# A synchronised DMA round trip between the internal row buffer and the weight region at the head of the SP queue

A Trainium2 kernel in raw Bass, reviewed for correctness before it was run.

## The reference

~~~python
import numpy as np
import jax
import jax.numpy as jnp
def _softmax(x, axis=-1):
    return jax.nn.softmax(x, axis=axis)
def _gelu(x):
    return jax.nn.gelu(x, approximate=True)
def _silu(x):
    return jax.nn.silu(x)
def _sigmoid(x):
    return jax.nn.sigmoid(x)
def _layernorm(x, axis=-1, eps=1e-05):
    m = jnp.mean(x, axis=axis, keepdims=True)
    v = jnp.var(x, axis=axis, keepdims=True)
    return (x - m) / jnp.sqrt(v + eps)
def _scatter_add(tgt, idx, src, axis=0):
    return tgt.at[idx].add(src)
def _segment_sum(src, seg, n):
    return jax.ops.segment_sum(src, seg, n)
kernel_name = 'mk_sandwich_d2_jaxref_r8_13e0ee'
def setup_inputs(seed: int=0):
    np.random.seed(seed)
    _w = jnp.asarray
    def _L0_attn_setup():
        import jax, jax.numpy as jnp
        import numpy as np
        import math
        D = 256
        H = 16
        HKV = 4
        HD = 128
        S = 32
        TOPK = 8
        RD = 32
        EPS = 1e-05
        def rms(x, w):
            var = jnp.mean(jnp.square(x), axis=-1, keepdims=True)
            return x * jax.lax.rsqrt(var + EPS) * w
        def hsa_forward(hidden_states, w_k, w_v, w_lmk, w_q_retr, w_q, w_o, g_chunk_norm, g_k_norm, g_pre_retr, g_q_retr, g_lmk, g_pre, g_q_norm):
            B, L, _ = hidden_states.shape
            residual = hidden_states
            x = rms(hidden_states, g_pre)
            C = L // S
            xc = rms(x, g_chunk_norm).reshape(B, C, S, D)
            k = (xc @ w_k.T).reshape(B, C, S, HKV, HD)
            v = (xc @ w_v.T).reshape(B, C, S, HKV, HD)
            k = rms(k, g_k_norm)
            landmarks = xc.mean(axis=2) @ w_lmk.T
            xr = rms(x, g_pre_retr)
            qr = rms(xr @ w_q_retr.T, g_q_retr)
            lmk = rms(landmarks, g_lmk)
            scores = jnp.einsum('bld,bcd->blc', qr, lmk) / math.sqrt(RD)
            pos = jnp.arange(L)[None, :, None]
            chunk_ends = (jnp.arange(C) + 1)[None, None, :] * S
            causal = pos >= chunk_ends
            scores = jnp.where(causal, scores, -jnp.inf)
            topk = min(TOPK, C)
            _, idx = jax.lax.top_k(scores, topk)
            idx = jnp.sort(idx, axis=-1)
            sel = jnp.take_along_axis(scores, idx, axis=-1)
            all_inf = jnp.all(sel == -jnp.inf, axis=-1, keepdims=True)
            sel = jnp.where(all_inf, 0.0, sel)
            rw = jax.nn.softmax(sel, axis=-1)
            rw = jnp.where(all_inf, 0.0, rw)
            q = (x @ w_q.T).reshape(B, L, H, HD)
            q = rms(q, g_q_norm)
            tok_idx = (idx[..., None] * S + jnp.arange(S)).reshape(B, L, topk * S)
            tok_idx = jnp.clip(tok_idx, 0, C * S - 1)
            kf = k.reshape(B, C * S, HKV, HD).transpose(0, 2, 1, 3)[:, None]
            vf = v.reshape(B, C * S, HKV, HD).transpose(0, 2, 1, 3)[:, None]
            ii = tok_idx[:, :, None, :, None]
            sel_k = jnp.take_along_axis(kf, ii, axis=3)
            sel_v = jnp.take_along_axis(vf, ii, axis=3)
            G = H // HKV
            qg = q.reshape(B, L, HKV, G, HD)
            att = jnp.einsum('blhgd,blhkd->blhgk', qg, sel_k) / math.sqrt(HD)
            att = att.reshape(B, L, HKV, G, topk, S)
            p = jax.nn.softmax(att, axis=-1)
            p = p * rw[:, :, None, None, :, None]
            sv = sel_v.reshape(B, L, HKV, topk, S, HD)
            out = jnp.einsum('blhgks,blhksd->blhgd', p, sv)
            out = out.reshape(B, L, H * HD) @ w_o.T
            return residual + out
        key = jax.random.key(seed)
        ks = jax.random.split(key, 8)
        std = 0.02
        f = lambda k, shp: jax.random.normal(k, shp, jnp.float32) * std
        return {'hidden_states': jax.random.normal(ks[0], (1, 128, D), jnp.float32), 'w_k': f(ks[1], (HKV * HD, D)), 'w_v': f(ks[2], (HKV * HD, D)), 'w_lmk': f(ks[3], (RD, D)), 'w_q_retr': f(ks[4], (RD, D)), 'w_q': f(ks[5], (H * HD, D)), 'w_o': f(ks[6], (D, H * HD)), 'g_chunk_norm': jnp.ones((D,), jnp.float32), 'g_k_norm': jnp.ones((HD,), jnp.float32), 'g_pre_retr': jnp.ones((D,), jnp.float32), 'g_q_retr': jnp.ones((RD,), jnp.float32), 'g_lmk': jnp.ones((RD,), jnp.float32), 'g_pre': jnp.ones((D,), jnp.float32), 'g_q_norm': jnp.ones((HD,), jnp.float32)}
    _L0_attn_in = _L0_attn_setup()
    def _L0_ffn_setup():
        import jax, jax.numpy as jnp
        import numpy as np
        SWIGLU_ALPHA = 1.702
        SWIGLU_LIMIT = 7.0
        B, S, H, E, K, I = (2, 256, 256, 32, 4, 128)
        key = jax.random.key(seed)
        ks = jax.random.split(key, 8)
        return {'hidden_states': jax.random.normal(ks[0], (B, S, H), jnp.float32), 'gate_w': jax.random.normal(ks[1], (E, H), jnp.float32) * 0.02, 'gate_b': jnp.zeros((E,), jnp.float32), 'w_gate': jax.random.normal(ks[2], (E, H, I), jnp.float32) * 0.02, 'b_gate': jnp.zeros((E, I), jnp.float32), 'w_up': jax.random.normal(ks[3], (E, H, I), jnp.float32) * 0.02, 'b_up': jnp.zeros((E, I), jnp.float32), 'w_down': jax.random.normal(ks[4], (E, I, H), jnp.float32) * 0.02, 'b_down': jnp.zeros((E, H), jnp.float32)}
    _L0_ffn_in = _L0_ffn_setup()
    def _L1_attn_setup():
        import jax, jax.numpy as jnp
        import numpy as np
        B, K, D = (4, 512, 256)
        key = jax.random.key(seed)
        k1, k2, k3 = jax.random.split(key, 3)
        x = jax.random.normal(k1, (B, K, D), dtype=jnp.float32)
        W = jax.random.normal(k2, (D, D), dtype=jnp.float32) / np.sqrt(D)
        b = jax.random.normal(k3, (D,), dtype=jnp.float32) * 0.02
        return {'x': x, 'W': W, 'b': b}
    _L1_attn_in = _L1_attn_setup()
    def _L1_ffn_setup():
        import jax, jax.numpy as jnp
        import numpy as np
        HIDDEN = 256
        INTER = 1024
        B, S = (4, 128)
        def _qmatmul(x, w_int8, scale):
            y = jnp.einsum('bsh,ho->bso', x, w_int8.astype(x.dtype))
            return y * scale
        key = jax.random.key(seed)
        ks = jax.random.split(key, 7)
        x = jax.random.normal(ks[0], (B, S, HIDDEN), dtype=jnp.float32)
        w_gate = jax.random.randint(ks[1], (HIDDEN, INTER), -128, 128, dtype=jnp.int32).astype(jnp.int8)
        w_up = jax.random.randint(ks[2], (HIDDEN, INTER), -128, 128, dtype=jnp.int32).astype(jnp.int8)
        w_down = jax.random.randint(ks[3], (INTER, HIDDEN), -128, 128, dtype=jnp.int32).astype(jnp.int8)
        s_gate = jax.random.uniform(ks[4], (INTER,), dtype=jnp.float32) * 0.02 + 0.001
        s_up = jax.random.uniform(ks[5], (INTER,), dtype=jnp.float32) * 0.02 + 0.001
        s_down = jax.random.uniform(ks[6], (HIDDEN,), dtype=jnp.float32) * 0.02 + 0.001
        return {'x': x, 'w_gate': w_gate, 'w_up': w_up, 'w_down': w_down, 's_gate': s_gate, 's_up': s_up, 's_down': s_down}
    _L1_ffn_in = _L1_ffn_setup()
    _d = {'L0_attn_hidden_states': _L0_attn_in['hidden_states'], 'L0_attn_w_k': _L0_attn_in['w_k'], 'L0_attn_w_v': _L0_attn_in['w_v'], 'L0_attn_w_lmk': _L0_attn_in['w_lmk'], 'L0_attn_w_q_retr': _L0_attn_in['w_q_retr'], 'L0_attn_w_q': _L0_attn_in['w_q'], 'L0_attn_w_o': _L0_attn_in['w_o'], 'L0_attn_g_chunk_norm': _L0_attn_in['g_chunk_norm'], 'L0_attn_g_k_norm': _L0_attn_in['g_k_norm'], 'L0_attn_g_pre_retr': _L0_attn_in['g_pre_retr'], 'L0_attn_g_q_retr': _L0_attn_in['g_q_retr'], 'L0_attn_g_lmk': _L0_attn_in['g_lmk'], 'L0_attn_g_pre': _L0_attn_in['g_pre'], 'L0_attn_g_q_norm': _L0_attn_in['g_q_norm'], 'L0_ffn_gate_w': _L0_ffn_in['gate_w'], 'L0_ffn_gate_b': _L0_ffn_in['gate_b'], 'L0_ffn_w_gate': _L0_ffn_in['w_gate'], 'L0_ffn_b_gate': _L0_ffn_in['b_gate'], 'L0_ffn_w_up': _L0_ffn_in['w_up'], 'L0_ffn_b_up': _L0_ffn_in['b_up'], 'L0_ffn_w_down': _L0_ffn_in['w_down'], 'L0_ffn_b_down': _L0_ffn_in['b_down'], 'L1_attn_W': _L1_attn_in['W'], 'L1_attn_b': _L1_attn_in['b'], 'L1_ffn_w_gate': _L1_ffn_in['w_gate'], 'L1_ffn_w_up': _L1_ffn_in['w_up'], 'L1_ffn_w_down': _L1_ffn_in['w_down'], 'L1_ffn_s_gate': _L1_ffn_in['s_gate'], 'L1_ffn_s_up': _L1_ffn_in['s_up'], 'L1_ffn_s_down': _L1_ffn_in['s_down']}
    _x0 = _d['L0_attn_hidden_states']
    _d['L0_attn_hidden_states'] = jax.random.normal(jax.random.fold_in(jax.random.key(seed), 1), (4, 256, 256), dtype=_x0.dtype)
    del _x0
    return _d
def reference(L0_attn_hidden_states, L0_attn_w_k, L0_attn_w_v, L0_attn_w_lmk, L0_attn_w_q_retr, L0_attn_w_q, L0_attn_w_o, L0_attn_g_chunk_norm, L0_attn_g_k_norm, L0_attn_g_pre_retr, L0_attn_g_q_retr, L0_attn_g_lmk, L0_attn_g_pre, L0_attn_g_q_norm, L0_ffn_gate_w, L0_ffn_gate_b, L0_ffn_w_gate, L0_ffn_b_gate, L0_ffn_w_up, L0_ffn_b_up, L0_ffn_w_down, L0_ffn_b_down, L1_attn_W, L1_attn_b, L1_ffn_w_gate, L1_ffn_w_up, L1_ffn_w_down, L1_ffn_s_gate, L1_ffn_s_up, L1_ffn_s_down):
    def _L0_attn_ref(hidden_states, w_k, w_v, w_lmk, w_q_retr, w_q, w_o, g_chunk_norm, g_k_norm, g_pre_retr, g_q_retr, g_lmk, g_pre, g_q_norm):
        import jax, jax.numpy as jnp
        import numpy as np
        import math
        D = 256
        H = 16
        HKV = 4
        HD = 128
        S = 32
        TOPK = 8
        RD = 32
        EPS = 1e-05
        def rms(x, w):
            var = jnp.mean(jnp.square(x), axis=-1, keepdims=True)
            return x * jax.lax.rsqrt(var + EPS) * w
        def hsa_forward(hidden_states, w_k, w_v, w_lmk, w_q_retr, w_q, w_o, g_chunk_norm, g_k_norm, g_pre_retr, g_q_retr, g_lmk, g_pre, g_q_norm):
            B, L, _ = hidden_states.shape
            residual = hidden_states
            x = rms(hidden_states, g_pre)
            C = L // S
            xc = rms(x, g_chunk_norm).reshape(B, C, S, D)
            k = (xc @ w_k.T).reshape(B, C, S, HKV, HD)
            v = (xc @ w_v.T).reshape(B, C, S, HKV, HD)
            k = rms(k, g_k_norm)
            landmarks = xc.mean(axis=2) @ w_lmk.T
            xr = rms(x, g_pre_retr)
            qr = rms(xr @ w_q_retr.T, g_q_retr)
            lmk = rms(landmarks, g_lmk)
            scores = jnp.einsum('bld,bcd->blc', qr, lmk) / math.sqrt(RD)
            pos = jnp.arange(L)[None, :, None]
            chunk_ends = (jnp.arange(C) + 1)[None, None, :] * S
            causal = pos >= chunk_ends
            scores = jnp.where(causal, scores, -jnp.inf)
            topk = min(TOPK, C)
            _, idx = jax.lax.top_k(scores, topk)
            idx = jnp.sort(idx, axis=-1)
            sel = jnp.take_along_axis(scores, idx, axis=-1)
            all_inf = jnp.all(sel == -jnp.inf, axis=-1, keepdims=True)
            sel = jnp.where(all_inf, 0.0, sel)
            rw = jax.nn.softmax(sel, axis=-1)
            rw = jnp.where(all_inf, 0.0, rw)
            q = (x @ w_q.T).reshape(B, L, H, HD)
            q = rms(q, g_q_norm)
            tok_idx = (idx[..., None] * S + jnp.arange(S)).reshape(B, L, topk * S)
            tok_idx = jnp.clip(tok_idx, 0, C * S - 1)
            kf = k.reshape(B, C * S, HKV, HD).transpose(0, 2, 1, 3)[:, None]
            vf = v.reshape(B, C * S, HKV, HD).transpose(0, 2, 1, 3)[:, None]
            ii = tok_idx[:, :, None, :, None]
            sel_k = jnp.take_along_axis(kf, ii, axis=3)
            sel_v = jnp.take_along_axis(vf, ii, axis=3)
            G = H // HKV
            qg = q.reshape(B, L, HKV, G, HD)
            att = jnp.einsum('blhgd,blhkd->blhgk', qg, sel_k) / math.sqrt(HD)
            att = att.reshape(B, L, HKV, G, topk, S)
            p = jax.nn.softmax(att, axis=-1)
            p = p * rw[:, :, None, None, :, None]
            sv = sel_v.reshape(B, L, HKV, topk, S, HD)
            out = jnp.einsum('blhgks,blhksd->blhgd', p, sv)
            out = out.reshape(B, L, H * HD) @ w_o.T
            return residual + out
        return hsa_forward(hidden_states, w_k, w_v, w_lmk, w_q_retr, w_q, w_o, g_chunk_norm, g_k_norm, g_pre_retr, g_q_retr, g_lmk, g_pre, g_q_norm)
    def _L0_ffn_ref(hidden_states, gate_w, gate_b, w_gate, b_gate, w_up, b_up, w_down, b_down):
        import jax, jax.numpy as jnp
        import numpy as np
        SWIGLU_ALPHA = 1.702
        SWIGLU_LIMIT = 7.0
        B, S, H, E, K, I = (2, 256, 256, 32, 4, 128)
        Bb, Ss, Hh = hidden_states.shape
        x = hidden_states.reshape(-1, Hh)
        logits = x @ gate_w.T + gate_b
        topk_logits, topk_idx = jax.lax.top_k(logits, K)
        topk_weight = jax.nn.softmax(topk_logits.astype(jnp.float32), axis=-1)
        flat_idx = topk_idx.reshape(-1)
        xs = jnp.repeat(x, K, axis=0)
        order = jnp.argsort(flat_idx)
        xt = xs[order]
        gid = flat_idx[order]
        group_sizes = jnp.bincount(flat_idx, length=E).astype(jnp.int32)
        gate = jax.lax.ragged_dot(xt, w_gate, group_sizes) + b_gate[gid]
        up = jax.lax.ragged_dot(xt, w_up, group_sizes) + b_up[gid]
        gate = jnp.minimum(gate, SWIGLU_LIMIT)
        up = jnp.clip(up, -SWIGLU_LIMIT, SWIGLU_LIMIT)
        glu = gate * jax.nn.sigmoid(SWIGLU_ALPHA * gate)
        activated = (up + 1.0) * glu
        outs = jax.lax.ragged_dot(activated, w_down, group_sizes) + b_down[gid]
        inv = jnp.argsort(order)
        outs = outs[inv].reshape(-1, K, Hh)
        y = jnp.sum(outs * topk_weight[..., None], axis=1).astype(x.dtype)
        return y.reshape(Bb, Ss, Hh)
    def _L1_attn_ref(x, W, b):
        import jax, jax.numpy as jnp
        import numpy as np
        B, K, D = (4, 512, 256)
        lam = jax.nn.sigmoid(jnp.einsum('bkd,ed->bke', x, W) + b)
        def step(s, inp):
            lam_t, u_t = inp
            s = lam_t * s + (1.0 - lam_t) * u_t
            return (s, s)
        s0 = jnp.zeros((x.shape[0], x.shape[2]), dtype=x.dtype)
        _, ys = jax.lax.scan(step, s0, (jnp.moveaxis(lam, 1, 0), jnp.moveaxis(x, 1, 0)))
        return jnp.moveaxis(ys, 0, 1)
    def _L1_ffn_ref(x, w_gate, w_up, w_down, s_gate, s_up, s_down):
        import jax, jax.numpy as jnp
        import numpy as np
        HIDDEN = 256
        INTER = 1024
        B, S = (4, 128)
        def _qmatmul(x, w_int8, scale):
            y = jnp.einsum('bsh,ho->bso', x, w_int8.astype(x.dtype))
            return y * scale
        gate = jax.nn.silu(_qmatmul(x, w_gate, s_gate))
        up = _qmatmul(x, w_up, s_up)
        fuse = gate * up
        return _qmatmul(fuse, w_down, s_down)
    x = L0_attn_hidden_states
    x = x + _layernorm(_L0_attn_ref(_layernorm(x, axis=-1), L0_attn_w_k, L0_attn_w_v, L0_attn_w_lmk, L0_attn_w_q_retr, L0_attn_w_q, L0_attn_w_o, L0_attn_g_chunk_norm, L0_attn_g_k_norm, L0_attn_g_pre_retr, L0_attn_g_q_retr, L0_attn_g_lmk, L0_attn_g_pre, L0_attn_g_q_norm), axis=-1)
    x = x + _layernorm(_L0_ffn_ref(_layernorm(x, axis=-1), L0_ffn_gate_w, L0_ffn_gate_b, L0_ffn_w_gate, L0_ffn_b_gate, L0_ffn_w_up, L0_ffn_b_up, L0_ffn_w_down, L0_ffn_b_down), axis=-1)
    x = x + _layernorm(_L1_attn_ref(_layernorm(x, axis=-1), L1_attn_W, L1_attn_b), axis=-1)
    x = x + _layernorm(_L1_ffn_ref(_layernorm(x, axis=-1), L1_ffn_w_gate, L1_ffn_w_up, L1_ffn_w_down, L1_ffn_s_gate, L1_ffn_s_up, L1_ffn_s_down), axis=-1)
    return x
_drawn_inputs = setup_inputs
def setup_inputs(seed=0):
    import zlib
    import numpy as np
    out = dict(_drawn_inputs(seed))
    spreads = {'L0_attn_g_chunk_norm': (1.0, 0.2),
     'L0_attn_g_k_norm': (1.0, 0.2),
     'L0_attn_g_pre_retr': (1.0, 0.6),
     'L0_attn_g_q_retr': (1.0, 0.6),
     'L0_attn_g_lmk': (1.0, 0.559),
     'L0_attn_g_pre': (1.0, 0.2),
     'L0_attn_g_q_norm': (1.0, 0.2),
     'L0_ffn_gate_b': (0.0, 0.1),
     'L0_ffn_b_gate': (0.0, 0.1),
     'L0_ffn_b_up': (0.0, 0.438),
     'L0_ffn_b_down': (0.0, 0.1)}
    factors = {'L1_attn_b': 8.0}
    for name, (base, spread) in spreads.items():
        noise = np.random.default_rng([zlib.crc32(name.encode()), seed]).standard_normal(out[name].shape)
        drawn = base * np.exp(spread * noise) if base else spread * noise
        out[name] = jnp.asarray(drawn.astype(out[name].dtype))
    for name, factor in factors.items():
        out[name] = (out[name] * factor).astype(out[name].dtype)
    return out
~~~

## The kernel before

This version passed the check below.

Parts that the change does not touch are left out, as marked.

~~~python
import functools
from contextlib import ExitStack
import concourse.bass as bass
from concourse import mybir
F32 = mybir.dt.float32
BF16 = mybir.dt.bfloat16
F16 = mybir.dt.float16
I8 = mybir.dt.int8
I32 = mybir.dt.int32
U32 = mybir.dt.uint32
F32R = mybir.dt.float32r
ALU = mybir.AluOpType
ACT = mybir.ActivationFunctionType
AX = mybir.AxisListType.X
P = 128
NT = 8
D = 256
HD = 128
H = 16
HKV = 4
G = H // HKV
E = 32
TILES = 63
EPS = 1e-5
ATTENTION = {
# ... lines 26 to 76 left out
LAST = """
# ... lines 78 to 93 left out
ON_DVE = ((3, 0), (4, 0), (5, 0), (6, 0), (6, 3), (7, 3))
# ... lines 95 to 121 left out
def program(nc, hs, wA, woT, cols, gpre, sdown, gateb, gl, gwT, wex, b3, WT, w8gu, w8d, cst, out):
    ctx = ExitStack()
    with ctx:
        base = {}
        def sb(name, shape, dt=F32):
            base[name] = nc.sbuf_base
            return ctx.enter_context(nc.sbuf_tensor(name, shape, dt))
# ... lines 129 to 131 left out
        def S(name):
            if name not in sems:
                sems[name] = ctx.enter_context(nc.semaphore(name))
# ... lines 135 to 137 left out
        ps = [ctx.enter_context(nc.psum_tensor(f"ps{i}", [P, 512], F32)) for i in range(8)]
        X = sb("X", [P, NT, D])
        Hh = sb("Hh", [P, NT, D])
        Y = sb("Y", [P, NT, D])
        xT = sb("xT", [P, 2, 1024])
        W = sb("W", [P, E * 768])
# ... lines 144 to 183 left out
        PT = W[:, 4864:5888].rearrange("p (a n) -> p a n", a=2)
# ... lines 185 to 188 left out
        V = [W[:, 16384 + 2048 * (t // 2) + 1024 + 512 * (t % 2):16384 + 2048 * (t // 2) + 1536 + 512 * (t % 2)] for t in range(8)]
# ... lines 190 to 209 left out
        RU = 5
# ... lines 211 to 224 left out
        OH = kh[:, 0, :].bitcast(BF16).rearrange("p (t k x) -> p t k x", t=8, k=4)
# ... lines 226 to 230 left out
        LO = [(Hh[:, g // 4, 64 * (g % 4):64 * (g % 4) + 64] if g < 28 else flat_lqs[:, 64 * (g - 28):64 * (g - 28) + 64]).bitcast(F16) for g in range(32)]
        n8 = sq[:, 0, 0:256].rearrange("p (x j) -> p x j", j=8)
        t3 = sq[:, 0, :].bitcast(BF16).rearrange("p (g x) -> p g x", x=32)
        TI = xT[:, 0, :].bitcast(F16).rearrange("p (g n) -> p g n", n=64)
        NX, NE, NY = 4, 3, 3
# ... lines 236 to 247 left out
        LM = W[:, 8192:10240].rearrange("p (k t) -> p k t", k=2)
        U = W[:, 10240:12288].rearrange("p (k t) -> p k t", k=2)
        SC = W[:, 12288:14336].rearrange("p (k t) -> p k t", k=2)
# ... lines 251 to 255 left out
        h2d = nc.dram_tensor("h2_rows", (1024, 256), F32, kind="Internal").ap()
        yd = nc.dram_tensor("y_rows", (TILES * 128, 256), F32, kind="Internal").ap()
# ... lines 258 to 262 left out
        NU = len(groups)
# ... lines 264 to 296 left out
        R = {"lqs": 1, "lmc": 2, "lmv": 3, "rrv": 4, "lmn": 5, "lmT": 6, "rscr": 7, "rsub": 8, "rw": 9,
             "lm": 1, "qrf": 2, "lmf": 4, "rsc": 5, "rep": 6, "lms": 1, "qrT": 3, "rexp": 4, "rl": 1, "rr": 2}
        T = {"wg1": 1, "tsel": 3, "ti": 4, "sel": 7, "tok": 8, "bg": 9, "his": 10, "posi": 11, "wgt": 12, "tself": 1, "inv": 2, "bgp": 3}
# ... lines 300 to 314 left out
        for j in range(TILES):
            for lag, name in ((0, "gather"), (2.5, "load"), (3, "mflip"), (3.55, "copy"), (4.5, "mup"), (4.6, "mgate"), (4.9, "lin"),
                              (5.6, "act1"), (5.9, "act2"), (6.4, "act3"), (7.3, "mdown")):
                moe.append((round(j + lag, 2), len(moe), name, j))
# ... lines 319 to 641 left out
        def scalar(ac):
# ... lines 643 to 700 left out
                    if u > 1:
                        ac.wait_ge(S("val"), nth["value", u - 2])
                    e.activation(PT[:, u % 2, :], ps[2 + u % 2][:, :], ACT.Copy).then_inc(S("pt"), 1)
                elif name == "o":
                    u = step[1]
                    b, un, n, pv = group(u)
                    v = un[0][0]
                    ac.wait_ge(S("val"), nth["value", u])
                    if b > 0:
                        ac.wait_ge(S("out"), max(nth["out", 2 * b - 2], nth["out", 2 * b - 1]))
                    else:
                        ac.wait_ge(S("b3"), 2)
                    hs = slice(4 * v, 4 * v + (8 if len(un) == 4 else 4))
                    if len(un) == 3:
                        e.activation(oT[:, 0, hs, 96:128], ps[4][:, 256:384].rearrange("p (h i) -> p h i", i=32), ACT.Copy)
                        to = oT[:, 1, hs, 0:64]
                    else:
                        to = oT[:, 0, hs, 32:96] if len(un) == 4 else oT[:, 1, hs, 64:128]
                    n = 512 if len(un) == 4 else 256
                    e.activation(to.rearrange("p h (c i) -> p c h i", c=2), ps[4][:, 0:n].rearrange("p (c h i) -> p c h i", c=2, i=32), ACT.Copy).then_inc(S("o"), 1)
                elif name == "c5e":
                    t = step[1]
                    if t == 7:
                        ac.wait_ge(S("h2"), nth["c4", t])
                        e.dma_start(h2d[t * 128:t * 128 + 128, :], Hh[:, t, :]).then_inc(S(f"d_h{t % 4}"), 16)
                    ac.wait_ge(S("h2f"), nth["c5", t])
                    e.activation(xT[:, :, t * 128:t * 128 + 128], ps[5][:, 0:256].rearrange("p (k q) -> p k q", k=2), ACT.Copy).then_inc(S("bank5"), 1)
            ac.wait_ge(S("t_dve"), T["wg1"])
            e.activation(wgt, wgt, ACT.Exp).then_inc(S("wg2"), 1)
            ac.wait_ge(S("d_w8"), 16)
            ac.wait_ge(S("out7"), 1)
            for c in range(8):
                e.activation(wg4f[:, 512 * c:512 * c + 512], w8[:, 512 * c:512 * c + 512], ACT.Copy).then_inc(S("w4"), 1)
            ac.wait_ge(S("d_w8d"), 16)
            for c in range(4):
                e.activation(wd4f[c // 2][:, 512 * (c % 2):512 * (c % 2) + 512], w8dn[:, 512 * c:512 * c + 512], ACT.Copy).then_inc(S("w4"), 1)
            for name, j in moe:
                if name == "load":
                    if j == 0:
                        ac.wait_ge(S("t_dve"), T["sel"])
                        ac.wait_ge(S("d_wex"), 7 * 16)
                        ac.wait_ge(S("t_dve"), T["his"])
                    if j > 1:
                        ac.wait_ge(S("up"), j - 1)
                    r = tile_regs(mybir.EngineType.Activation, j)
                    e.activation(sq[:, j % 2, :], W[:, bass.ds(r, 512)], ACT.Copy).then_inc(S("wl"), 1)
                elif name == "mgate":
                    g = eg[j % NE]
                    ac.wait_ge(S("ga"), j + 1)
                    e.activation(g[:, 256:384], g[:, 0:128], ACT.Sigmoid, scale=1.702).then_inc(S("sg"), 1)
                elif name == "mdown":
                    ac.wait_ge(S("dn"), j + 1)
                    if j >= NY:
                        ac.wait_ge(S(f"d_y{j % NY}"), 16 * (j // NY))
                    e.activation(yb[j % NY], ps[6 + j % 2][:, 0:256], ACT.Copy).then_inc(S("yc"), 1)
            for step in last:
                name, k = step[0], nth[step]
                if name == "first":
                    t = step[1]
                    ac.wait_ge(S("t_dve"), T["wgt"])
                    if t < 2:
                        ac.wait_ge(S(f"d_c{t}_0"), 16)
                    else:
                        ac.wait_ge(S(f"d_c{t}"), 64)
                    e.activation(Y[:, t, :], yg[t][:, 0, :], ACT.Copy, scale=wgt[:, t, 0:1]).then_inc(S("first"), 1)
                elif name == "lnn":
                    n, b = step[1:]
                    if (n, b) in ON_DVE:
                        continue
                    ac.wait_ge(S("nm"), normed[n, b][1] // 2)
                    for t in pair(b)[0]:
                        dst = (Hh if n in (4, 6) else Y)[:, t, :]
                        src = X[:, t, :] if n in (4, 6) else sc_of(t) if n == 5 else Y[:, t, :]
                        e.activation(dst, src, ACT.Identity, bias=nm[:, n, t:t + 1], scale=rs[:, n, t:t + 1]).then_inc(S("norm_act"), 1)
                elif name == "cflip":
                    b = step[1]
                    ac.wait_ge(S("hf"), k)
                    e.activation(xT[:, :, pair(b)[2]], ps[0][:, :].rearrange("p (k q) -> p k q", k=2), ACT.Copy).then_inc(S("bank0"), 1)
                elif name == "gmm":
                    b = step[1]
                    ac.wait_ge(S("gm"), k)
                    ac.wait_ge(S("nb"), 1)
                    for o in range(2):
                        e.activation(LM[:, o, pair(b)[2]], ps[4][:, 256 * o:256 * o + 256], ACT.Sigmoid, bias=cl_b[:, o:o + 1])
                        a = e.activation(U[:, o, pair(b)[2]], ps[4][:, 256 * o:256 * o + 256], ACT.Sigmoid, bias=nb[:, o:o + 1], scale=-1.0)
                    a.then_inc(S("sig"), 1)
                elif name == "fflip":
                    b = step[1]
                    ac.wait_ge(S("ff"), k)
                    e.activation(xh[:, :, pair(b)[2]], ps[1][:, :].rearrange("p (k q) -> p k q", k=2), ACT.Copy).then_inc(S("xh"), 1)
                elif name == "up":
                    b, i = step[1:]
                    r = up_rank[b, i]
                    ac.wait_ge(S(f"g{i % 2}"), r)
                    if r > 1:
                        ac.wait_ge(S(f"fu{i % 2}"), r - 1)
                    e.activation(sq[:, i % 2, 0:256], ps[2 if i % 2 == 0 else 6][:, 0:256], ACT.Silu, scale=cl_sg[:, i:i + 1]).then_inc(S(f"silu{i % 2}"), 1)
                elif name == "split":
                    b, kk = step[1:]
                    ac.wait_ge(S("fu0"), 4 * b + kk + 1)
                    ac.wait_ge(S("fu1"), 4 * b + kk + 1)
                    ac.wait_ge(S("mix"), 4)
                    if b > 1:
                        ac.wait_ge(S("dd"), down_both[b - 2])
                    e.activation(fh_w[b % 2][:, 512 * kk:512 * kk + 512], fu[(4 * b + kk) % 3], ACT.Copy).then_inc(S("fh"), 1)
        def gpsimd(po):
            e = po.e
            e.memset(ones[:, :], 1.0).then_inc(S("ones"), 1)
            e.memset(mh[:, :], -0.5).then_inc(S("ones"), 1)
            po.wait_ge(S("ones"), 2)
            def power(dst, src, n):
                m = mh[:, 0:n]
                if len(dst.shape) == 3:
                    m = m.rearrange("p (a b) -> p a b", b=dst.shape[2])
                return e.tensor_tensor(dst, src, m[0:dst.shape[0]], ALU.pow)
            for step in att["POOL"]:
                name, k = step[0], nth[step]
                if name == "pre_a":
                    s = slice(2 * step[1], 2 * step[1] + 2)
                    po.wait_ge(S("var"), var[step])
                    power(rs[:, 0, s], ve[:, 0, s], 2).then_inc(S("rstd"), 1)
                elif name == "pre_b":
                    s = slice(2 * step[1], 2 * step[1] + 2)
                    po.wait_ge(S("ms1"), k)
                    power(r1[:, s], r1t[:, s], 2).then_inc(S("r1"), 1)
                elif name == "pre_d":
                    s = slice(2 * step[1], 2 * step[1] + 2)
                    po.wait_ge(S("msx"), k)
                    power(cc[:, s], ssx[:, s], 2).then_inc(S("cc"), 1)
                elif name == "k_a":
                    t = step[1]
                    po.wait_ge(S("kms"), k)
                    power(rk[:, t, :], ssk[:, t, :], 4).then_inc(S("rk"), 1)
                elif name == "r_rl":
                    po.wait_ge(S("r_dve"), R["lmv"])
                    power(rl, ssl, 1).then_inc(S("r_pool"), 1)
                elif name == "r_ss":
                    po.wait_ge(S("r_dve"), R["rrv"])
                    power(rr, ssr, 8).then_inc(S("r_pool"), 1)
                elif name == "qp":
                    b, kv = step[1:]
                    po.wait_ge(S("qv"), nth["qm", b, kv])
                    power(rq[:, b, kv, :], ssq[:, b, kv, :], 7).then_inc(S("rq"), 1)
                elif name == "zero":
                    po.wait_ge(S("b3"), 2)
                    e.memset(oT[:, 0, :, 0:32], 0.0).then_inc(S("first_rows"), 1)
                elif name == "weigh":
                    u = step[1]
                    b, un, n, pv = group(u)
                    P3 = pv.rearrange("p (a s) -> p a s", s=32)
                    po.wait_ge(S("wt"), nth["sum", u])
                    e.tensor_tensor(P3, P3, sme[:, u % RU, 0:n].unsqueeze(2).to_broadcast([P, n, 32]), ALU.mult).then_inc(S("p"), 1)
                elif name == "c1":
                    t = step[1]
                    po.wait_ge(S("var"), var[step])
                    power(rs[:, 1, t:t + 1], ve[:, 1, t:t + 1], 1).then_inc(S("rstd"), 1)
                elif name == "c2":
                    t = step[1]
                    po.wait_ge(S("y1"), nth["c2", t])
                    e.tensor_tensor(X[:, t, :], X[:, t, :], Y[:, t, :], ALU.add).then_inc(S("x2"), 1)
                elif name == "c3":
                    t = step[1]
                    po.wait_ge(S("var"), var[step])
                    power(rs[:, 2, t:t + 1], ve[:, 2, t:t + 1], 1).then_inc(S("rstd"), 1)
            po.wait_ge(S("t_dve"), T["tok"])
            for i in range(4):
                po.wait_ge(S(f"d_h{i}"), 32)
            po.wait_ge(S("out7"), 1)
            for name, j in moe:
                if name == "gather":
                    if j >= NX:
                        po.wait_ge(S("xf"), j - NX + 1)
                    e.indirect_dma_start(xg[j % NX], None, h2d, bass.IndirectOffsetOnAxis(ap=tki[:, j:j + 1], axis=0)).then_inc(S(f"d_g{j % NX}"), 16)
            for j in range(TILES - NY, TILES):
                po.wait_ge(S(f"d_y{j % NY}"), 16 * (j // NY + 1))
            po.wait_ge(S("dn"), TILES)
            po.wait_ge(S("t_dve"), T["posi"])
            for step in last:
                name, k = step[0], nth[step]
                if name == "gather":
                    t, kk = step[1:]
                    e.indirect_dma_start(yg[t][:, kk, :], None, yd, bass.IndirectOffsetOnAxis(ap=rank_i[:, 4 * t + kk:4 * t + kk + 1], axis=0)).then_inc(
                        S(f"d_c{t}_{kk}" if t < 2 else f"d_c{t}"), 16)
                elif name == "lnp":
                    n, b = step[1:]
                    s2 = pair(b)[1]
                    po.wait_ge(S("var"), var[stat_of(n, b)])
                    power(rs[:, n, s2], ve[:, n, s2], 2).then_inc(S("rstd"), 1)
                elif name == "split":
                    b, kk = step[1:]
                    c5 = slice(512 * kk, 512 * kk + 512)
                    po.wait_ge(S("fh"), k)
                    e.tensor_tensor(fl_w[b % 2][:, c5], fu[(4 * b + kk) % 3], fh_w[b % 2][:, c5].bitcast(F32), ALU.subtract).then_inc(S("fl"), 1)
        def sync(sp):
            e = sp.e
            def load(name, dst, src):
                e.dma_start(dst, src).then_inc(S("d_" + name), 16)
            def weights(e0, e1):
                load("wex", W[:, e0 * 768:e1 * 768], wex[:, e0 * 768:e1 * 768])
            hs_v = hs.rearrange("(t p) d -> p t d", p=P)
            for b in range(4):
                load(f"x{b}", X[:, 2 * b:2 * b + 2, :], hs_v[:, 2 * b:2 * b + 2, :])
            load("wkv", wkv_s, wA[:, :, 2048:3136])
            load("gl", gl_s[:, :], gl)
            load("wq", wq_s, wA[:, :, 0:2048])
            load("wo", wo_s[:, :, :], woT)
            load("sdn", sdn_s[:, :], sdown.partition_broadcast(P))
            load("gb", gb_s[:, :], gateb.partition_broadcast(P))
            load("gw", gw_s[:, :, :], gwT)
            weights(3, 6)
            load("b3", b3f, b3[:, 256:512])
            for step in att["SP"]:
                name, k = step[0], nth[step]
                if name == "w_b":
                    sp.wait_ge(S("x1"), 8)
                    load("bg", gpre_s[0:32, :], b3[0:32, 0:256])
                elif name == "h2s":
                    t = step[1]
                    sp.wait_ge(S("h2"), nth["c4", t])
                    load(f"h{t % 4}", h2d[t * 128:t * 128 + 128, :], Hh[:, t, :])
                elif name == "w_q":
                    sp.wait_ge(S("lq"), 8)
                    sp.wait_ge(S("V"), 8)
                    sp.wait_ge(S("kT"), 8)
                    weights(0, 3)
                    sp.wait_ge(S("q"), 32)
                    weights(11, 16)
                elif name == "w_v":
                    sp.wait_ge(S("val"), nth["value", 29])
                    weights(16, 21)
                    weights(21, 29)
                elif name == "w_end":
                    sp.wait_ge(S("sc"), NU)
                    load("w8", qT1[:, 2560:3584].bitcast(I32).rearrange("p (k n) -> p k n", k=2), w8gu)
                    load("w8d", qT1[:, 3584:4096].bitcast(I32).rearrange("p (i n) -> p i n", n=64), w8d)
                    load("W", Wt_s, WT)
                    sp.wait_ge(S("val"), NU)
                    weights(29, 32)
                    weights(6, 11)
            for j in range(TILES):
                sp.wait_ge(S("yc"), j + 1)
                e.dma_start(yd[j * 128:j * 128 + 128, :], yb[j % NY]).then_inc(S(f"d_y{j % NY}"), 16)
            for b in range(4):
                for t in pair(b)[0]:
                    sp.wait_ge(S("xo"), t + 1)
                    e.dma_start(out[t * 128:t * 128 + 128, :], X[:, t, :]).then_inc(S("d_out"), 16)
            sp.wait_ge(S("d_out"), 8 * 16)
        def vector(v):
            e = v.e
            x_in = {}
            def variance(n, t0, t1, src, sem):
                a = [v.mark(e.bn_stats(st[:, n, t, :], src(t))) for t in range(t0, t1)]
                for t in range(t0, t1):
                    v.wait_ge(v.own, a[t - t0])
                    c = v.mark(e.bn_aggr(mv[:, n, t, :], st[:, n, t, :]))
                v.wait_ge(v.own, c)
                e.tensor_scalar(ve[:, n, t0:t1], mv[:, n, t0:t1, 1], EPS, None, ALU.add).then_inc(S(sem), 1)
            def normal(n, t, dst, src):
                return e.tensor_scalar(dst, src, mv[:, n, t, 0:1], rs[:, n, t:t + 1], ALU.subtract, ALU.mult)
            def mean_eps(src, scale):
                return e.tensor_scalar(src, src, scale, EPS, ALU.mult, ALU.add)
            zero = v.mark(e.memset(B[:, 0, :], 0.0))
            c_gk = c_gl = made_H = None
            H_at, k_c, oh, m8 = {}, {}, {}, {}
            for step in att["DVE"]:
                name, k = step[0], nth[step]
                if name == "pre_a":
                    b = step[1]
                    v.wait_ge(S(f"d_x{b}"), 16)
                    variance(0, 2 * b, 2 * b + 2, lambda t: X[:, t, :], "var")
                elif name == "pre_b":
                    b = step[1]
                    s = slice(2 * b, 2 * b + 2)
                    v.wait_ge(S("rstd"), rstd["pre_a", b])
                    a = v.mark(e.tensor_tensor(r1t[:, s], rs[:, 0, s], rs[:, 0, s], ALU.mult))
                    for t in (2 * b, 2 * b + 1):
                        H_at[t] = v.mark(normal(0, t, Hh[:, t, :], X[:, t, :]))
                    v.wait_ge(v.own, a)
                    a = v.mark(e.tensor_tensor(r1t[:, s], r1t[:, s], mv[:, 0, s, 1], ALU.mult))
                    v.wait_ge(v.own, a)
                    mean_eps(r1t[:, s], 1.0).then_inc(S("ms1"), 1)
                elif name == "pre_c":
                    b = step[1]
                    v.wait_ge(S("r1"), nth["pre_b", b])
                    v.wait_ge(S("d_gpre"), 16)
                    for t in (2 * b, 2 * b + 1):
                        v.wait_ge(v.own, H_at[t])
                        e.scalar_tensor_tensor(out=Y[:, t, :], in0=Hh[:, t, :], scalar=r1[:, t:t + 1], in1=gpre_s[:, :], op0=ALU.mult, op1=ALU.mult).then_inc(S("x1"), 1)
                elif name == "pre_d":
                    b = step[1]
                    s = slice(2 * b, 2 * b + 2)
                    v.wait_ge(S("ssx"), 2 * nth["pre_c", b])
                    mean_eps(ssx[:, s], 1.0 / D).then_inc(S("msx"), 1)
                elif name == "pre_e":
                    b = step[1]
                    s = slice(2 * b, 2 * b + 2)
                    v.wait_ge(S("cc"), nth["pre_d", b])
                    a = v.mark(e.tensor_tensor(c2[:, s], cc[:, s], cc[:, s], ALU.mult))
                    v.wait_ge(v.own, a)
                    k_c[b] = v.mark(e.tensor_scalar(c2[:, s], c2[:, s], 1.0 / HD, None, ALU.mult))
                elif name == "k_const":
                    v.wait_ge(S("d_cols"), 16)
                    c_gk = v.mark(e.tensor_scalar(gqk, cl_gk, cl_gq, HD ** -0.5, ALU.mult, ALU.mult))
                    v.wait_ge(S("d_gl"), 16)
                    c_gl = v.mark(e.tensor_scalar(glq, gl_s[:, 0:1], gl_s[:, 1:2], 32 ** -0.5, ALU.mult, ALU.mult))
                elif name == "k_a":
                    t = step[1]
                    v.wait_ge(S("ksq"), k)
                    e.tensor_reduce(ssk[:, t, :], sq[:, t % 2, :].rearrange("p (h d) -> p h d", d=128), AX, ALU.add).then_inc(S("ksum"), 1)
                    v.wait_ge(S("ksum"), k)
                    v.wait_ge(v.own, k_c[t // 2])
                    e.tensor_scalar(ssk[:, t, :], ssk[:, t, :], c2[:, t:t + 1], EPS, ALU.mult, ALU.add).then_inc(S("kms"), 1)
                elif name == "k_b":
                    t = step[1]
                    v.wait_ge(S("rk"), nth["k_a", t])
                    if t > 1:
                        v.wait_ge(S("kf"), nth["k_b", t - 2])
                    e.scalar_tensor_tensor(
                        out=kh[:, t % 2, :].rearrange("p (h d) -> p h d", d=128), in0=ps[t % 4][:, :].rearrange("p (h d) -> p h d", d=128), scalar=cc[:, t:t + 1],
                        in1=rk[:, t, :].unsqueeze(2).to_broadcast([P, 4, 128]), op0=ALU.mult, op1=ALU.mult).then_inc(S("kh"), 1)
                elif name == "k_e":
                    t = step[1]
                    v.wait_ge(S("kf"), nth["k_b", t])
                    v.wait_ge(v.own, c_gk)
                    e.tensor_scalar(kT[t // 2][:, :, (t % 2) * 128:(t % 2) * 128 + 128], ps[t % 4][:, :].rearrange("p (h k) -> p h k", k=128),
                                    gqk, None, ALU.mult).then_inc(S("kT"), 1)
                elif name == "r_start":
                    v.wait_ge(S("lq"), 8)
                    v.wait_ge(S("cc"), 4)
                    e.tensor_tensor(lqs, mm_v, cc.unsqueeze(2).to_broadcast([P, 8, 64]), ALU.mult).then_inc(S("r_dve"), 1)
                elif name == "r_mean":
                    v.wait_ge(S("r_pe"), R["lm"])
                    e.tensor_copy(lm, ps[0][0:32, 0:32]).then_inc(S("r_dve"), 1)
                elif name == "r_rl":
                    v.wait_ge(S("r_act"), R["lms"])
                    mean_eps(ssl, 1.0 / 32).then_inc(S("r_dve"), 1)
                elif name == "r_ss":
                    v.wait_ge(S("r_dve"), R["lqs"])
                    a = v.mark(e.tensor_tensor(lqq, lqs[:, :, 32:64], lqs[:, :, 32:64], ALU.mult))
                    v.wait_ge(v.own, a)
                    a = v.mark(e.tensor_reduce(ssr, lqq, AX, ALU.add))
                    v.wait_ge(v.own, a)
                    mean_eps(ssr, 1.0 / 32).then_inc(S("r_dve"), 1)
                elif name == "r_lm":
                    v.wait_ge(S("r_pool"), R["rl"])
                    e.tensor_scalar(lm, lm, rl, None, ALU.mult).then_inc(S("r_dve"), 1)
                elif name == "r_score":
                    v.wait_ge(S("r_pe"), R["lmf"])
                    v.wait_ge(v.own, c_gl)
                    e.tensor_scalar(lmT, ps[0][0:32, 0:32], glq, None, ALU.mult).then_inc(S("r_dve"), 1)
                elif name == "r_soft":
                    v.wait_ge(S("r_pe"), R["rsc"])
                    v.wait_ge(S("r_pool"), R["rr"])
                    e.tensor_tensor(rwS, sc_ps, rr.unsqueeze(2).to_broadcast([P, 8, 8]), ALU.mult).then_inc(S("r_dve"), 1)
                    v.wait_ge(S("r_dve"), R["rscr"])
                    v.wait_ge(S("d_cst"), 16)
                    a = v.mark(e.tensor_tensor(rwS, rwS, negm, ALU.add))
                    v.wait_ge(v.own, a)
                    a = v.mark(e.tensor_reduce(rwm, rwS, AX, ALU.max))
                    v.wait_ge(v.own, a)
                    e.tensor_tensor(rwS, rwS, rwm.unsqueeze(2).to_broadcast([P, 8, 8]), ALU.subtract).then_inc(S("r_dve"), 1)
                elif name == "r_weight":
                    v.wait_ge(S("r_act"), R["rexp"])
                    a = v.mark(e.tensor_tensor(rwS, rwS, mask, ALU.mult))
                    v.wait_ge(v.own, a)
                    a = v.mark(e.tensor_reduce(rws, rwS, AX, ALU.add))
                    v.wait_ge(v.own, a)
                    a = v.mark(e.tensor_tensor(rws, rws, allm, ALU.add))
                    v.wait_ge(v.own, a)
                    a = v.mark(e.reciprocal(rws, rws))
                    v.wait_ge(v.own, a)
                    e.tensor_tensor(rwS, rwS, rws.unsqueeze(2).to_broadcast([P, 8, 8]), ALU.mult).then_inc(S("r_dve"), 1)
                elif name == "r_spread":
                    v.wait_ge(S("ssx"), 8)
                    v.wait_ge(S("xT"), 4)
                    v.wait_ge(S("d_cst"), 16)
                    spr = v.mark(e.tensor_copy(spread.rearrange("p c (h i) -> p c h i", h=4), ident.rearrange("p (c i) -> p c i", c=4).unsqueeze(2).to_broadcast([P, 4, 4, 32])))
                    v.wait_ge(v.own, spr)
                elif name == "r_rep":
                    v.wait_ge(S("r_pe"), R["rep"])
                    for c, at in ((4, 0), (5, 4), (3, 9), (1, 12), (1, 13), (2, 14), (2, 16), (6, 18), (7, 24)):
                        i = e.tensor_copy(rwG[:, :, at:at + c], rep_ps[:, c % 4, c // 4::2, 0:c])
                    i.then_inc(S("rwG"), 1)
                elif name == "z_turn":
                    v.wait_ge(S("kT"), 8)
                    v.wait_ge(S("r_act"), R["qrT"])
                    for i in range(2):
                        e.memset(ps[2 + i][:, :], 0.0).then_inc(S("zero"), 1)
                elif name == "s_bias":
                    v.wait_ge(S("d_b3"), 16)
                    a = v.mark(e.tensor_copy(b3s[:, :], b3f))
                    v.wait_ge(v.own, a)
                    a = v.mark(e.tensor_tensor(bh, b3f, b3s[:, :], ALU.subtract))
                    v.wait_ge(v.own, a)
                    e.tensor_copy(b3s[32:64, :], bh[32:64, :]).then_inc(S("b3"), 1)
                    a = v.mark(e.tensor_copy(b3s[64:96, :], bh[64:96, :]))
                    v.wait_ge(v.own, a)
                    a = v.mark(e.tensor_tensor(bh[64:96, :], bh[64:96, :], b3s[64:96, :], ALU.subtract))
                    v.wait_ge(v.own, a)
                    e.tensor_copy(b3s[64:96, :], bh[64:96, :]).then_inc(S("b3"), 1)
                elif name == "s_const":
# ... lines 1102 to 1420 left out
def layout(x):
# ... lines 1422 to 1442 left out
    a["b3"] = np.tile(b, (3, 1))
# ... lines 1444 to 1449 left out
def kernel(**inputs):
# ... lines 1451 to 1456 left out
    for name, a in layout({k: _np.asarray(v) for k, v in inputs.items()}).items():
        arrays[f"in_{name}"] = a
        args.append(nc.dram_tensor(f"in_{name}", a.shape, _mybir.dt.from_np(a.dtype), kind="ExternalInput").ap())
    args.append(nc.dram_tensor("out_0", (1024, 256), _mybir.dt.float32, kind="ExternalOutput").ap())
# ... lines 1461 to 1464 left out
~~~

## The change

Before its first input loads, the SP queue brings a 128-row block of the internal DRAM buffer `yd` into a 256-column slice of `W`, then stores that slice to another block of `yd`. Each transfer is waited for on a semaphore of its own, `d_junk`, so the round trip is complete before SP issues any real load. The slice of `W` and both blocks of `yd` get their real contents later in the kernel, so the result is meant to stay the same.

~~~diff
--- before.py
+++ after.py
@@ -897,8 +897,12 @@
                 e.dma_start(dst, src).then_inc(S("d_" + name), 16)
             def weights(e0, e1):
                 load("wex", W[:, e0 * 768:e1 * 768], wex[:, e0 * 768:e1 * 768])
             hs_v = hs.rearrange("(t p) d -> p t d", p=P)
+            load('junk', W[:, 8192:8448], yd[0:128, :])
+            sp.wait_ge(S('d_junk'), 16)
+            e.dma_start(yd[256:384, :], W[:, 8192:8448]).then_inc(S('d_junk'), 16)
+            sp.wait_ge(S('d_junk'), 32)
             for b in range(4):
                 load(f"x{b}", X[:, 2 * b:2 * b + 2, :], hs_v[:, 2 * b:2 * b + 2, :])
             load("wkv", wkv_s, wA[:, :, 2048:3136])
             load("gl", gl_s[:, :], gl)
~~~

## The check

The check is the build for the chip, then a run in the instruction-level simulator with its race detector on. The run must end, and the outputs must be finite and agree with the reference within bounds. The ways it can end:

A. it passes
B. a data race: two accesses to the same memory (SBUF, PSUM or DRAM) that nothing orders, a PSUM bank conflict among them
C. a semaphore race: a wait that different increments can meet, or an increment or clear that is not ordered with a wait and can change what the wait sees
D. deadlock or hang: instructions wait on each other for ever, whether the build finds the cycle, the simulator stops, or the run times out
E. NaN or inf turns up in an output or on the way
F. wrong values: finite, but they differ from the reference by more than the check allows
G. a read of memory that was never written or still holds another tile's data, or an access out of bounds
H. the build refuses the kernel: no space, an operand or instruction that the hardware rules do not allow, or a check of the builder such as low-precision accumulation
I. the chip stops the program with an error

## The review, before the run

**Source of the first DMA.** This is the place that deserves the least trust. `load('junk', W[:, 8192:8448], yd[0:128, :])` is now the first DMA that SP issues. `yd` is declared with `kind="Internal"`, so no input fills it. The only other writer shown is `e.dma_start(yd[j * 128:j * 128 + 128, :], yb[j % NY])`. That sits in the TILES loop behind `sp.wait_ge(S("yc"), j + 1)`, in the same queue and much later. Rows 0..127 are first written at j = 0, so the load reads 128 x 256 words that nothing has written.

The simulator holds NaN there. The second DMA then moves those words from `W` to rows 256..383.

**Can the junk reach an output?** Rows 256..383 are tile j = 2, which the j = 2 store overwrites completely. The final gathers from `yd` run on POOL. They come after its waits on `d_y{j % NY}` for the last NY tiles and on `posi`, so they see only real rows. Wrong values, or NaN in `out`, are therefore unlikely. If the run fails, it fails at the read itself.

**The slice of W.** Columns 8192..8447 lie inside expert 10's weights, which `weights(6, 11)` (4608..8447) writes after `val` reaches NU. They also lie in `LM`, which is used only in the last phase.

The attention-phase owner is in omitted lines. `weights(11, 16)` starts at 8448 and waits for `q` to reach 32. The `wq` load takes 2 x 2048 = 4096 columns. Together these suggest that `wq_s` covers 8192..12287. If so, its load comes later in the same queue, behind the wait for 32, and PE readers follow `d_wq`. A compute engine writing this slice at start-up would be a race, but no visible line does so. The first memsets go to `ones`, `mh` and `B`; the placement of `B` is not shown.

**Order between the two DMAs.** The Trainium skill's page "DMA: Bandwidth & Descriptors" says that sharing a queue does not order dependent DMAs, and that only the full completion count does. Here `sp.wait_ge(S('d_junk'), 16)` stands between the load and the store, and `sp.wait_ge(S('d_junk'), 32)` follows the store. RAW on `W` is closed by the first wait. WAR on `W` against later loads, and WAW on `yd` rows 256..383 against tile 2, are closed by the second. WAR on `yd` rows 0..127 against tile 0 is closed by the first.

**Semaphore counts.** `load` builds the name `"d_" + name`, so both forms reach `d_junk`. The increments are 16 + 16 and the waits are 16 and then 32. Only one increment is in flight at a time, so no other increment can meet a wait. One semaphore is added; the total is not visible.

**Deadlock.** SP waits only for its own two DMAs. Neither waits for another engine, so the other loads are merely delayed.

**Shapes and bounds.** `W[:, 8192:8448]` is [128, 256] F32, and both `yd` slices are [128, 256] F32. 8448 is below 24576, and row 384 is below 8064. There is no cast and no partition stepping. No PSUM bank is touched.

**Conclusion.** Ordering, counts and final values close. The read of never-written DRAM does not, because no line before it writes `yd`. What stays open is whether the simulator objects when only DMA engines carry the words, and whether it reports an unwritten read or a NaN.

Chances: A 28%, B 5%, C 1%, D 1%, E 24%, F 1%, G 38%, H 1%, I 1%.

Forecast: G

## The result

The version produced NaN or inf.

~~~text
NonfiniteError: y_rows has 32768 nan elements, 100%
~~~

## Why

**The fault.** The first added line is `load('junk', W[:, 8192:8448], yd[0:128, :])`. Its source is the internal tensor `yd`, declared as `nc.dram_tensor("y_rows", (TILES * 128, 256), F32, kind="Internal")`. No input fills an internal tensor, so its contents come only from the kernel's own stores.

The only other store to `yd` in the code shown is in SP's tile loop: `e.dma_start(yd[j * 128:j * 128 + 128, :], yb[j % NY])`. It stands much later in the same queue, behind `sp.wait_ge(S("yc"), j + 1)`. When SP starts, rows 0 to 127 have therefore never been written. The simulator fills such memory with NaN.

**The arithmetic of the message.** `yd[0:128, :]` is 128 x 256 = 32768 elements. The tool reports `y_rows has 32768 nan elements, 100%`. The whole tensor has 63 x 128 x 256 = 2064384 elements, so the 100% refers to one 128-row block, not to `y_rows` as a whole. Every element of that block is NaN, as expected of a block no store has touched.

**Which of the two DMAs was stopped.** Both added DMAs access a 32768-element block of `y_rows`: the load reads rows 0 to 127 and the store `e.dma_start(yd[256:384, :], W[:, 8192:8448])` writes rows 256 to 383. The message names neither rows nor instruction.

A check of the source operand would fire at the load. A check that looks only at what an instruction writes would be expected to name `W` first, because the load puts the same NaN there. The load's source is thus the likelier place, but a check confined to DRAM writes would fit the store, and the message does not exclude it. The root is the same either way, since the store can only pass on what the load read.

**What has nothing to do with it.** The two waits on `d_junk` order the transfers properly: 16 after the load, 32 after the store. They make the copy complete, but cannot give the source a value. The choice of columns 8192 to 8447 and of rows 256 to 383 does not matter to this message either.

**Repair.** None is shown. The smallest is to delete the four added lines. What remains is the version before the change, which passed the check; no other run of the repair is shown. This removes the cause, because nothing then reads `yd` before the tile loop stores to it.

If a round trip at this place is wanted, its source must hold data. `hs[0:128, :]` is an input block of the same width, and using it as the load's source would feed finite words to both DMAs (not run). Deleting only the store would leave the unwritten read in place; whether the check would then object is not shown (not run).

**What stays open.** No run shows whether the rest of the changed kernel would have ended with correct outputs had the check let the NaN through.

## On a chip

Probably only the checker objects: on a chip the load would move whatever bytes that DRAM holds, tile 2's store later rewrites rows 256 to 383, and POOL gathers from `yd` only after waiting for all 21 stores on each `d_y` semaphore. This rests on the code shown, and for the slice of `W` on the review's inference that `wq_s` rewrites it before use; no chip run is shown. The sure cost is time, since two DMAs are waited for one after the other ahead of SP's first input load.

## The review in hindsight

The review named the cause but chose another letter. It found that the first DMA reads rows that "nothing has written", counted "128 x 256 words", and wrote "The simulator holds NaN there." That is exactly the 32768 of the message.

What missed is the weighing of the two letters. The words "NaN in `out`, are therefore unlikely. If the run fails, it fails at the read itself." are not contradicted by the message, but they do not settle which letter a failure at the read falls under. Case E also covers NaN "on the way".

The review's own sentence pointed there. Since the simulator holds NaN in the unwritten rows of `yd`, the load's F32 read of them is seen here as a NaN value. The source is an internal DRAM tensor, read as F32; that left a finiteness check as a likely first objection. The review did leave this open, with "whether it reports an unwritten read or a NaN", and gave E 24% against 38% for G.

Its checks of the waits, the `d_junk` counts, the bounds and the later overwrite of tile 2's rows agree with the code.

## What to carry to other kernels

When a change adds a transfer from an internal DRAM tensor, find the first store to those exact rows in code order and confirm that it is ordered before the read. Correct semaphores around a copy say nothing about whether its source holds data. In this simulator unwritten memory is NaN, and the check can stop the run on a NaN in an intermediate buffer even when the code would overwrite it before any output uses it. Comparing the element count in the message with the size of each access narrows down which one is meant; here both added DMAs have that size, so the count alone does not tell them apart.
